# A change to a kernel

A Trainium2 kernel in raw Bass. Each change is traced through the code before it is run; then its result is given, and at the end why.

## The inputs

From the reference program:

~~~python
kernel_name = 'mk_xattn_ffn_d2_seqx_r4_53aaa3'
~~~

The reference program's inputs, by name, type and shape:

~~~text
x: float32 [4, 512, 256]
ctx_1024: float32 [4, 64, 256]
mask_1x1xSxS2_ik1: int32 [1, 1, 512, 64]
L0_xattn_tab_g: float32 [256]
L0_xattn_tab_b: float32 [256]
L0_xattn_vid_g: float32 [256]
L0_xattn_vid_b: float32 [256]
L0_xattn_Wq: float32 [256, 768]
L0_xattn_Wk: float32 [256, 768]
L0_xattn_Wv: float32 [256, 768]
L0_xattn_q_g: float32 [768]
L0_xattn_q_b: float32 [768]
L0_xattn_k_g: float32 [768]
L0_xattn_k_b: float32 [768]
L0_xattn_Wo: float32 [768, 256]
L0_xattn_bo: float32 [256]
L0_ffn_w1_w: float32 [1024, 256]
L0_ffn_w1_s: float32 [1024]
L0_ffn_w2_w: float32 [1024, 256]
L0_ffn_w2_s: float32 [1024]
L0_ffn_h1_w: float32 [1024, 1024]
L0_ffn_h1_s: float32 [1024]
L0_ffn_h2_w: float32 [1024, 1024]
L0_ffn_h2_s: float32 [1024]
L0_ffn_w3_w: float32 [256, 1024]
L0_ffn_w3_s: float32 [256]
L1_xattn_Wq: float32 [256, 256]
L1_xattn_bq: float32 [256]
L1_xattn_Wk: float32 [256, 256]
L1_xattn_bk: float32 [256]
L1_xattn_Wv: float32 [256, 256]
L1_xattn_bv: float32 [256]
L1_xattn_Wo: float32 [256, 256]
L1_xattn_bo: float32 [256]
L1_ffn_gate_w: float32 [256, 8]
L1_ffn_gate_b: float32 [8]
L1_ffn_w1: float32 [8, 256, 1024]
L1_ffn_b1: float32 [8, 1024]
L1_ffn_w2: float32 [8, 1024, 256]
L1_ffn_b2: float32 [8, 256]
~~~

## The kernel

This version passes the check below. Parts that the changes do not touch are left out, as marked.

~~~python
from contextlib import ExitStack
import numpy as np
import concourse.bass as bass
from concourse import mybir
F32 = mybir.dt.float32
F32R = mybir.dt.float32r
I32 = mybir.dt.int32
U32 = mybir.dt.uint32
ALU = mybir.AluOpType
ACT = mybir.ActivationFunctionType
AX = mybir.AxisListType
P = 128
B, S, D = 4, 512, 256
KEYS = 64
ROWS = B * KEYS
TT = S // P
NT = B * TT
KD = D // P
H0, DH0 = 12, 64
INNER = H0 * DH0
PAIRS = H0 // 2
HALF = INNER // 2
HP = H0 // 2
# ... lines 24 to 27 left out
HID = 1024
KH = HID // P
# ... lines 30 to 34 left out
for _name, _n in (("vid_g", KD), ("vid_b", KD), ("tab_g", KD), ("tab_b", KD), ("q_g", PAIRS), ("q_b", PAIRS),
                  ("k_g", PAIRS), ("k_b", PAIRS), ("bq", KD), ("bk", KD), ("w1_s", KH), ("w2_s", KH),
                  ("h1_s", KH), ("h2_s", KH)):
    COLS[_name] = NCOLS
    NCOLS += _n
ROW_AT, NROWS = {}, 0
for _name, _n in (("bo0", D), ("s3", D), ("bv", D), ("bo1", D), ("gate_b", E)):
    ROW_AT[_name] = NROWS
    NROWS += _n
CONST_AT, NCONST = {}, 0
for _name, _n in (("ident", P), ("before", P), ("ones", P), ("kmask", G1), ("vmask", TT * P), ("down", E),
# ... lines 46 to 53 stand in the diff
def after(eng, sem, turn, per_turn, n):
    eng.wait_ge(sem, turn * per_turn + (n + 1))
class Order:
    def __init__(self, eng, sem, turn=None, per_turn=0):
        self.eng, self.sem, self.turn, self.per_turn, self.n = eng, sem, turn, per_turn, 0
    def mark(self, ins):
        ins.then_inc(self.sem, 1)
        self.n += 1
    def join(self):
        if self.turn is None:
            self.eng.wait_ge(self.sem, self.n)
        else:
            after(self.eng, self.sem, self.turn, self.per_turn, self.n)
    def step(self, ins):
        self.mark(ins)
        self.join()
    def end(self):
        assert self.n == self.per_turn, (self.n, self.per_turn)
def build(nc, x, ctxt, mask, cols_d, rows_d, const_d, wk0_d, wv0_d, wq0_d, wo0_d, wk1_d, wv1_d, wq1_d, wo1_d,
          fw1_d, fw2_d, fh1_d, fh2_d, fw3_d, gate_w_d, ew1_d, eb1_d, ew2_d, eb2_d, sorted_x, sorted_y, ffn_copy, out):
    top = ExitStack()
    with top:
        base = -(-nc.sbuf_base // 128) * 128
        def at(name, shape, kb, dt=F32):
            return nc.alloc_sbuf_tensor_at(name, shape, dt, offset=base + int(kb * 1024))
        def sem(name):
            return top.enter_context(nc.semaphore(name))
        x_res = at("x_res", [P, NT, D], 0)
# ... lines 82 to 86 left out
        rstd = at("rstd", [P, NT], 21.4375)
# ... lines 88 to 94 left out
        head_sum = at("head_sum", [P, TT, H1], 26.5)
        k1T = at("k1T", [P, NG1, ROWS], 27)
        v1 = at("v1", [P, B, D], 29)
# ... lines 98 to 100 left out
        keep = at("keep", [P, TT, KEYS], 205.5)
        fill = at("fill", [P, TT, KEYS], 206.5)
        x_in = at("x_in", [P, TT, D], 199.5)
        fw1 = at("fw1", [P, KD, HID], 37.5)
        fw2 = at("fw2", [P, KD, HID], 45.5)
        fh1 = at("fh1", [P, KH, HID], 53.5)
        fw3 = at("fw3", [P, KH, D], 85.5)
        fh2 = at("fh2", [P, KH, HID], 93.5)
        v0 = at("v0", [P, B, INNER], 93.5)
        k0T = at("k0T", [P, PAIRS, ROWS], 105.5)
        wq0 = at("wq0", [P, KD, INNER], 111.5)
# ... lines 112 to 124 stand in the diff
        wv1 = at("wv1", [P, KD, D], 143.5)
        c_raw = at("c_raw", [P, 2, D], 145.5)
        ctx_norm = at("ctx_norm", [P, 2, D], 147.5)
        kvT = at("kvT", [P, KD, ROWS], 149.5)
        kvT2 = at("kvT2", [P, KD, B, 2, KEYS], 151.5)
        cT = at("cT", [P, KD, ROWS], 155.5)
        cT2 = at("cT2", [P, KD, B, 2, KEYS], 157.5)
        k_norm = at("k_norm", [P, 2, INNER], 161.5)
        mask_i = at("mask_i", [P, TT, KEYS], 167.5, I32)
        zeros = at("zeros", [P, D], 168.5)
        f_ha = [at("f_ha_" + n, [P, KH, S], kb, F32R) for n, kb in (("hi", 125.5), ("lo", 141.5))]
        f_hb = [at("f_hb_" + n, [P, KH, S], kb, F32R) for n, kb in (("hi", 157.5), ("lo", 173.5))]
        f_xT = [at("f_xT_" + n, [P, KD, S], kb, F32R) for n, kb in (("hi", 157.5), ("lo", 161.5))]
        f_raw = at("f_raw", [P, 3, S], 189.5)
        any_bits = at("any_bits", [P, KD * HID + KH * HID // 2 + KH * D // 2], 125.5, I32)
        f_tmp = at("f_tmp", [P, 2, D], 195.5)
        f_new = at("f_new", [P, 2, D], 197.5)
        c_tok = at("c_tok", [P, TT, H1, KEYS], 127.5)
        c_pT = at("c_pT", [P, PAIRS1, S], 143.5)
        c_xT = at("c_xT", [P, KD, S], 159.5)
        c_tmp = at("c_tmp", [P, 2, D], 163.5)
        k1_blocks = at("k1_blocks", [P, NG1, G1, KEYS], 181.5)
# ... lines 147 to 149 left out
        c_new = at("c_new", [P, 2, D], 197.5)
# ... lines 151 to 182 left out
        ps = top.enter_context(nc.psum_tensor("ps", [P, 8, 512], F32))
        def con(name, n):
            return const[:, CONST_AT[name]:CONST_AT[name] + n]
        def col(name, i=0):
            return cols[:, COLS[name] + i:COLS[name] + i + 1]
        def row(name, n=D):
            return rows[:, ROW_AT[name]:ROW_AT[name] + n]
        ident = con("ident", P)
        x_tiles = x.rearrange("b (j p) d -> p (b j) d", p=P)
        out_tiles = out.rearrange("b (j p) d -> p (b j) d", p=P)
        ld_small, ld_kv, ld_x, ld_attn, ld_ffn, ld_h2 = (sem(n) for n in (
            "ld_small", "ld_kv", "ld_x", "ld_attn", "ld_ffn", "ld_h2"))
        zero_filled, ffn_copied = sem("zero_filled"), sem("ffn_copied")
        loop_sems = []
# ... lines 197 to 206 stand in the diff
                                         "y_taken", "var", "norm", "dve"))
        f_bits_sum, f_bits_or, f_checked, f_check_own = (sem("f_" + n) for n in ("bits_sum", "bits_or", "checked",
                                                                                 "check_own"))
        c_tp_full, c_tp_out, c_q_full, c_q_out, c_s_full, c_s_taken, c_pv_full, c_pv_out, c_wo_full, c_wo_taken, \
            c_sub, c_exp, c_prob, c_blocks, c_var, c_norm, c_rows, c_dve = (loop_sem("c_" + n) for n in (
                "tp_full", "tp_out", "q_full", "q_out", "s_full", "s_taken", "pv_full", "pv_out", "wo_full",
                "wo_taken", "sub", "exp", "prob", "blocks", "var", "norm", "rows", "dve"))
        e_tp_full, e_xT, e_up_full, e_pre, e_h, e_ht_full, e_hT, e_down_full, e_y_out, e_y_free = (
            loop_sem("e_" + n) for n in ("tp_full", "xT", "up_full", "pre", "h", "ht_full", "hT", "down_full",
# ... lines 216 to 218 left out
        def moments(order, i, chunks):
            nc.vector.nop(nofuse=True)
            for c, chunk in enumerate(chunks):
                order.mark(nc.vector.bn_stats(stats[:, i, 6 * c:6 * c + 6], chunk))
            order.join()
            nc.vector.nop(nofuse=True)
            order.step(nc.vector.bn_aggr(mean_var[:, i, :], stats[:, i, 0:6 * len(chunks)]))
        def add_eps(i, n=1):
            return nc.vector.tensor_scalar_add(var_eps[:, i:i + n], mean_var[:, i:i + n, 1], EPS)
        def rstd_pow(i, n=1):
            return nc.gpsimd.tensor_tensor(rstd[:, i:i + n], var_eps[:, i:i + n], con("minus_half", n), ALU.pow)
        def center_scale(dst, src, i):
            return nc.vector.tensor_scalar(dst, src, mean_var[:, i, 0:1], rstd[:, i:i + 1], ALU.subtract, ALU.mult)
        p_var, p_rstd, p_cnorm, p_knorm, p_pe, p_act, p_v1, p_dve, p_zero = (sem("p_" + n) for n in (
            "var", "rstd", "cnorm", "knorm", "pe", "act", "v1", "dve", "zero"))
        with nc.Block() as block:
            @block.sync
            def _(sp):
# ... lines 237 to 240 left out
                for dst, src in ((wv0, wv0_d), (wk0, wk0_d), (wk1, wk1_d), (wv1, wv1_d)):
                    sp.dma_start(dst[:], src).then_inc(ld_kv, 16)
                sp.dma_start(mask_i[:], mask.rearrange("a b (j p) k -> p (a b j) k", p=P)).then_inc(ld_kv, 16)
                sp.dma_start(x_res[:], x_tiles).then_inc(ld_x, 16)
                for dst, src in ((wq0, wq0_d), (wo0, wo0_d), (wq1, wq1_d), (wo1, wo1_d), (gate_w, gate_w_d)):
                    sp.dma_start(dst[:], src).then_inc(ld_attn, 16)
                for dst, src in zip(ffn_copy, (fw1_d, fw2_d, fh1_d, fw3_d, fh2_d)):
                    sp.dma_start(dst, src).then_inc(ffn_copied, 16)
                sp.wait_ge(ffn_copied, 16 * 5)
                for dst, src in zip((fw1, fw2, fh1, fw3), ffn_copy):
                    sp.dma_start(dst[:], src).then_inc(ld_ffn, 16)
                sp.wait_ge(p_zero, 3)
                sp.dma_start(sorted_x.rearrange("(t p) d -> p t d", p=P),
                             zeros[:].unsqueeze(1).broadcast_to([P, MT, D])).then_inc(zero_filled, 16)
                sp.wait_ge(zero_filled, 16)
            @block.gpsimd
            def _(pool):
# ... lines 258 to 262 left out
                pool.memset(k0_blocks[:], 0.0).then_inc(p_zero, 1)
                pool.memset(v0_blocks[:], 0.0).then_inc(p_zero, 1)
                pool.wait_ge(ld_small, 64)
                for n, (i, m) in enumerate(((0, 2), (2, 1), (3, 1), (0, NT), (0, NT))):
                    pool.wait_ge(p_var, n + 1)
                    rstd_pow(i, m).then_inc(p_rstd, 1)
            @block.vector
            def _(dve):
# ... lines 271 to 274 left out
                add_eps(0, 2).then_inc(p_var, 1)
# ... lines 276 to 279 left out
                for i in range(2):
                    center_scale(ctx_norm[:, i, :], c_raw[:, i, :], i).then_inc(p_cnorm, 1)
# ... lines 282 to 285 left out
                for r in range(2):
                    dve.wait_ge(p_pe, 9 + r)
                    banks = [ps[:, 2 * r + h, 0:HALF] for h in range(2)]
                    moments(order, 2 + r, banks)
                    add_eps(2 + r).then_inc(p_var, 1)
                    dve.wait_ge(p_rstd, 2 + r)
                    center_scale(k_norm[:, r, :].rearrange("p (h n) -> p h n", h=2),
                                 ps[:, 2 * r:2 * r + 2, 0:HALF], 2 + r).then_inc(p_knorm, 1)
# ... lines 294 to 298 left out
                for n, src in ((0, x_res), (1, xn)):
# ... lines 300 to 305 left out
                    add_eps(0, NT).then_inc(p_var, 1)
# ... lines 307 to 360 left out
            def _(act):
                for n, (bank, one, two) in enumerate(((0, kvT, kvT2), (2, cT, cT2))):
                    for k in range(KD):
                        act.wait_ge(p_pe, 2 * n + k + 1)
                        src = ps[:, bank + k, 0:ROWS]
                        how = dict(scale=col("tab_g", k), bias=col("tab_b", k)) if n == 0 else {}
                        nc.scalar.activation(one[:, k, :], src, ACT.Identity, **how).then_inc(p_act, 1)
                        twice = src.rearrange("p (b s) -> p b s", b=B)
                        for half in range(2):
                            ins = nc.scalar.activation(two[:, k, :, half, :], twice, ACT.Identity, **how)
                        ins.then_inc(p_act, 1)
                for b in range(B):
                    act.wait_ge(p_pe, 5 + b)
                    nc.scalar.activation(v0[:, b, :].rearrange("p (h n) -> p h n", h=2),
                                         ps[:, 4 + 2 * (b % 2):6 + 2 * (b % 2), 0:HALF], ACT.Identity)\
                        .then_inc(p_act, 1)
                for o in range(NG1):
                    act.wait_ge(p_pe, 11 + o)
                    nc.scalar.activation(k1T[:, o, :], ps[:, 4 + 2 * o, 0:ROWS], ACT.Identity, bias=col("bk", o))\
                        .then_inc(p_act, 1)
                for g in range(PAIRS):
# ... lines 382 to 404 stand in the diff
            pool.tensor_copy(mean_all[:, bass.ts(turn, TT)], mean_var[:, 0:TT, 0]).then_inc(norm, 1)
        def normalise(pool, dst, batch, done, done_turn, per_turn, first):
            def wide(ap):
                return ap.unsqueeze(2).broadcast_to([P, TT, D])
            pool.nop(nofuse=True)
            pool.tensor_tensor(dst, x_res[:, bass.ts(batch, TT), :], wide(mean_all[:, bass.ts(batch, TT)]),
                               ALU.subtract).then_inc(done, 1)
# ... lines 412 to 544 stand in the diff
                        order.step(nc.vector.tensor_reduce(top_.rearrange("p (h n) -> p h n", h=2), banks, AX.X,
                                                           ALU.max))
                        for h in range(2):
                            ins = nc.vector.tensor_tensor(
                                a_tok[:, j, h * HALF:(h + 1) * HALF].rearrange("p (n k) -> p n k", k=KEYS),
                                banks[:, h], top_[:, h * HP:(h + 1) * HP].unsqueeze(2).broadcast_to([P, HP, KEYS]),
# ... lines 551 to 573 stand in the diff
            n -= RING
            if n < 0:
                after(pe, f_y_taken, turn, TT, 0)
            elif n < 2 * KH:
                after(pe, *((f_up_taken, turn, KH) if n % 2 else (f_act_out, turn, F_HID)), n // 2 + 1)
            elif n < 4 * KH:
                after(pe, f_act_out, turn, F_HID, KH + n - 2 * KH + 1)
            else:
                after(pe, f_y_taken, turn, TT, n - 4 * KH + 1)
        F_MM = 4 * KH + TT
        with nc.Block() as block:
            @block.sync
            def _(sp):
                sp.dma_start(fh2[:], ffn_copy[4]).then_inc(ld_h2, 16)
# ... lines 588 to 594 stand in the diff
            def _(pe):
                def product(exact, out, w, x, w_at, x_at, signal, swap=False, ready=None):
                    n = w.shape[1]
                    def passes(one_pass):
                        for k in range(n):
                            if ready is not None:
# ... lines 601 to 620 left out
                with pe.Fori(0, B) as i:
                    first = pe.value_load(inexact[0:1, 0:1])
# ... lines 623 to 648 left out
            def _(act):
                with act.Fori(0, B) as i:
                    for k in range(KD):
                        after(act, f_tp_full, i, KD, k + 1)
                        nc.scalar.activation(f_xT[0][:, k, :], ps[:, k, :], ACT.Identity).then_inc(f_x_hi, 1)
                    for m in range(F_HID):
# ... lines 655 to 658 left out
                        nc.scalar.activation(f_raw[:, m % 3, :], ps[:, ring_bank(n), :],
                                             ACT.Silu if m < KH else ACT.Gelu,
                                             scale=col(("w1_s", "h1_s", "h2_s")[m // KH], o)).then_inc(f_act_out, 1)
            @block.vector
            def _(dve):
                order = Order(dve, f_check_own)
                for c, weights in enumerate(((fw1, fw2, fh1, fw3), (fh2,))):
# ... lines 666 to 679 left out
                    order.step(nc.vector.tensor_scalar(any_bits[:, 0:used], any_bits[:, 0:used], 0xFFF, None,
                                                       ALU.bitwise_and))
                    nc.vector.tensor_reduce(weight_bits_f[:, c:c + 1], any_bits[:, 0:used], AX.X, ALU.max)\
# ... lines 683 to 685 left out
                with dve.Fori(0, B) as i:
                    order = Order(dve, f_dve, i, F_HID + 3 * TT)
# ... lines 688 to 691 left out
                    for m in range(F_HID):
                        o = m % KH
                        raw = f_raw[:, m % 3, :]
                        if m < KH:
                            after(dve, f_mm_full, i, F_MM, 2 * o + 2)
                            after(dve, f_act_out, i, F_HID, m + 1)
                            nc.vector.scalar_tensor_tensor(raw, ps[:, ring_bank(2 * o + 1), :], col("w2_s", o), raw,
                                                           ALU.mult, ALU.mult).then_inc(f_up_taken, 1)
                            after(dve, f_up_taken, i, KH, o + 1)
                        else:
                            after(dve, f_act_out, i, F_HID, m + 1)
# ... lines 703 to 710 stand in the diff
            @block.sync
            def _(sp):
                sp.dma_start(ew1[:], ew1_d.rearrange("e p k n -> p e k n")).then_inc(ld_ew, 16)
                sp.dma_start(ew2[:, 0:EARLY], ew2_d[0:EARLY].rearrange("e p k n -> p e k n")).then_inc(ld_ew, 16)
            @block.gpsimd
            def _(pool):
                pool.sem_inc(c_in, 2)
                with pool.Fori(0, B) as i:
                    after(pool, c_pv_full, i, NG1, 0)
                    pool.nop(nofuse=True)
                    for o in range(NG1):
                        pool.tensor_tensor(k1_blocks[:, o],
                                           k1T[:, o, bass.ts(i, KEYS)].unsqueeze(1).broadcast_to([P, G1, KEYS]),
                                           con("kmask", G1).unsqueeze(2).broadcast_to([P, G1, KEYS]), ALU.mult)\
                            .then_inc(c_blocks, 1)
                        pool.tensor_tensor(v1_blocks[:, o * TT:(o + 1) * TT, :],
# ... lines 727 to 733 stand in the diff
            @block.tensor
            def _(pe):
                with pe.Fori(0, B) as i:
                    after(pe, c_in, i, 2, 2)
                    after(pe, c_tp_out, i, C_TP, 0)
                    for k in range(KD):
                        for j in range(TT):
                            ins = nc.tensor.transpose(ps[:, k, j * P:(j + 1) * P], x_in[:, j, k * P:(k + 1) * P],
                                                      ident)
                        ins.then_inc(c_tp_full, 1)
                    after(pe, c_tp_out, i, C_TP, KD)
                    after(pe, c_wo_taken, i, TT, 0)
# ... lines 746 to 775 left out
                    for j in range(TT):
# ... lines 777 to 780 left out
                        ins.then_inc(c_wo_full, 1)
            @block.scalar
            def _(act):
                with act.Fori(0, B) as i:
                    for k in range(KD):
                        after(act, c_tp_full, i, C_TP, k + 1)
                        nc.scalar.activation(c_xT[:, k, :], ps[:, k, :], ACT.Identity).then_inc(c_tp_out, 1)
                    for o in range(NG1):
                        after(act, c_q_full, i, NG1, o + 1)
                        nc.scalar.activation(c_qT[:, o, :], ps[:, 6 + o, :], ACT.Identity, scale=DH1 ** -0.5,
                                             bias=scaled[:, 2 * PAIRS + o:2 * PAIRS + o + 1]).then_inc(c_q_out, 1)
# ... lines 792 to 794 left out
                    for g in range(PAIRS1):
                        after(act, c_tp_full, i, C_TP, KD + g + 1)
                        nc.scalar.activation(c_pT[:, g, :], ps[:, g % 2, :], ACT.Identity).then_inc(c_tp_out, 1)
                    for o in range(NG1):
                        after(act, c_pv_full, i, NG1, o + 1)
                        nc.scalar.activation(c_oT[:, o, :], ps[:, 6 + o, :], ACT.Identity).then_inc(c_pv_out, 1)
            @block.vector
            def _(dve):
                with dve.Fori(0, B) as i:
                    order = Order(dve, c_dve, i, 8 * TT)
                    def subtract_max(j):
                        after(dve, c_s_full, i, TT, j + 1)
                        mask_row = keep[:, j:j + 1, :].broadcast_to([P, G1, KEYS])
                        for o in range(NG1):
                            ins = nc.vector.tensor_tensor(
                                c_tok[:, j, o * G1:(o + 1) * G1, :],
                                ps[:, 2 + 2 * (j % 2) + o, :].rearrange("p (g k) -> p g k", k=KEYS), mask_row,
                                ALU.mult)
# ... lines 813 to 817 left out
                        order.step(nc.vector.tensor_tensor(c_tok[:, j], c_tok[:, j],
                                                           fill[:, j:j + 1, :].broadcast_to([P, H1, KEYS]), ALU.add))
                        top_ = head_max[:, j, :]
                        order.step(nc.vector.tensor_reduce(top_, c_tok[:, j], AX.X, ALU.max))
                        nc.vector.tensor_tensor(c_tok[:, j], c_tok[:, j],
                                                top_.unsqueeze(2).broadcast_to([P, H1, KEYS]), ALU.subtract)\
                            .then_inc(c_sub, 1)
                    def divide(j):
                        after(dve, c_exp, i, TT, j + 1)
                        sums = head_sum[:, j, :]
                        order.step(nc.vector.tensor_reduce(sums, c_tok[:, j], AX.X, ALU.add))
                        order.step(nc.vector.reciprocal(sums, sums))
                        nc.vector.tensor_tensor(c_tok[:, j], c_tok[:, j],
                                                sums.unsqueeze(2).broadcast_to([P, H1, KEYS]), ALU.mult)\
                            .then_inc(c_prob, 1)
                    subtract_max(0)
                    for j in range(TT):
# ... lines 835 to 842 stand in the diff
                             "scattered", "gathered", "combined", "stored"))
        with nc.Block() as block:
            @block.sync
            def _(sp):
                sp.dma_start(ew2[:, EARLY:E], ew2_d[EARLY:E].rearrange("e p k n -> p e k n")).then_inc(ld_ew, 16)
                sp.wait_ge(scattered, 16 * NT)
                sp.wait_ge(expert_ready, 1)
                with sp.Fori(0, MT // TURN) as i:
                    for u in range(TURN):
                        t = i * TURN + u
                        e = sp.value_load(expert[0:1, bass.ts(t, 1)], min_val=0, max_val=E - 1)
                        after(sp, e_y_out, i, TURN, u)
                        for dst, src in ((xs[:, u, :], sorted_x[bass.ts(t, P), :]),
                                         (eb1[:, u, :], eb1_d[bass.ts(e, 1), :].broadcast_to([P, HID])),
                                         (eb2[:, u, :], eb2_d[bass.ts(e, 1), :].broadcast_to([P, D]))):
                            sp.dma_start(dst, src).then_inc(e_loaded[u], 16)
                for b in range(B):
                    sp.wait_ge(combined, TT * (b + 1))
                    sp.dma_start(out_tiles[:, b * TT:(b + 1) * TT, :], x_res[:, b * TT:(b + 1) * TT, :])\
                        .then_inc(stored, 16)
                sp.wait_ge(stored, 16 * B)
            @block.gpsimd
            def _(pool):
# ... lines 866 to 869 left out
                with pool.Fori(0, MT // TURN) as i:
                    for u in range(TURN):
                        after(pool, e_y_out, i, TURN, TURN + u)
                        pool.dma_start(sorted_y[bass.ts(i * TURN + u, P), :], ys[:, u, :]).then_inc(e_stored, 16)
# ... lines 874 to 899 left out
                nc.tensor.matmul(ps[:, 3, 0:P], con("before", P), hot, start=True, stop=True).then_inc(g_mm, 1)
# ... lines 901 to 955 left out
            def _(act):
                for b in range(B):
                    for k in range(KD):
# ... lines 959 to 961 left out
                        nc.scalar.activation(g_xT[:, b % 2, k, :], ps[:, k, :], ACT.Identity).then_inc(g_out, 1)
                act.wait_ge(g_v, 1)
                nc.scalar.activation(g_e[:], g_e[:], ACT.Exp).then_inc(g_act, 1)
                with act.Fori(0, MT // TURN) as i:
                    for u in range(TURN):
                        for h in range(2):
                            after(act, e_pre, i, 2 * TURN, 2 * u + h + 1)
                            half = h_tok[:, u % 2, h * S:(h + 1) * S]
                            nc.scalar.activation(half, half, ACT.Gelu).then_inc(e_h, 1)
            @block.vector
            def _(dve):
# ... lines 973 to 975 left out
                dve.wait_ge(g_mm, B)
# ... lines 977 to 991 left out
                dve.wait_ge(g_mm, B + 2)
# ... lines 993 to 1024 left out
                def biased(i, v):
                    for h in range(2):
                        after(dve, e_up_full, i, 2 * TURN, 2 * v + h + 1)
                        nc.vector.tensor_tensor(h_tok[:, v % 2, h * S:(h + 1) * S], ps[:, 2 + 2 * (v % 2) + h, :],
                                                eb1[:, v % TURN, h * S:(h + 1) * S], ALU.add).then_inc(e_pre, 1)
                def tile(i, u, more=True):
# ... lines 1031 to 1040 left out
                    nc.vector.tensor_tensor(ys[:, u, :], ps[:, 1, 0:D], eb2[:, u, :], ALU.add).then_inc(e_y_out, 1)
# ... lines 1042 to 1049 left out
                for t in range(NT):
                    nc.vector.scalar_tensor_tensor(x_res[:, t, :], y_back[:, t, :], weight[:, t:t + 1], x_res[:, t, :],
                                                   ALU.mult, ALU.add).then_inc(combined, 1)
# ... lines 1053 to 1105 left out
~~~

## The check

Each version is built for the chip and then run in the instruction-level simulator with its race detector on. The run must end, and the outputs must be finite and agree with the reference within bounds. A version can fail by a data race, a semaphore race, a deadlock, NaN or inf, wrong values, a read of memory that it has not written, or a refusal by the build. The simulator fills memory that was never written with NaN and refuses most reads of bytes that still belong to an earlier tile.

## Change 1, to the kernel above

~~~diff
--- before.py
+++ after.py
@@ -46,8 +46,6 @@
                   ("full", NT), ("tile_no", MT), ("minus_half", NT)):
     CONST_AT[_name] = NCONST
     NCONST += _n
-A_TP = KD + 2 * PAIRS
-A_MM = 2 * TT
 C_TP = KD + PAIRS1
 F_HID = 3 * KH
 RING = 6
@@ -112,13 +110,14 @@
         wo0 = at("wo0", [P, PAIRS, D], 117.5)
         k0_blocks = at("k0_blocks", [P, PAIRS, P], 123.5)
         v0_blocks = at("v0_blocks", [P, PAIRS, P], 126.5)
-        a_tok = at("a_tok", [P, TT, INNER], 129.5)
+        a_q = at("a_q", [P, TT, INNER], 129.5)
+        a_tok = at("a_tok", [P, TT, INNER], 141.5)
         a_feat = at("a_feat", [P, PAIRS, S], 153.5)
         a_pT = at("a_pT", [P, PAIRS, S], 165.5)
         a_xT = at("a_xT", [P, KD, S], 177.5)
         a_tmp = at("a_tmp", [P, 2, D], 181.5)
         xn = at("xn", [P, NT, D], 183.5)
-        a_new = at("a_new", [P, 2, D], 149.5)
+        a_new = at("a_new", [P, 2, D], 203.5)
         wk0 = at("wk0", [P, KD, INNER], 129.5)
         wv0 = at("wv0", [P, KD, INNER], 135.5)
         wk1 = at("wk1", [P, KD, D], 141.5)
@@ -197,10 +196,12 @@
         def loop_sem(name):
             loop_sems.append(sem(name))
             return loop_sems[-1]
-        a_tp_full, a_tp_out, a_mm_full, a_mm_taken, a_pv_full, a_pv_out, a_wo_full, a_wo_taken, a_exp, a_prob, \
-            a_blocks, a_var, a_rstd, a_norm, a_dve = (loop_sem("a_" + n) for n in (
-                "tp_full", "tp_out", "mm_full", "mm_taken", "pv_full", "pv_out", "wo_full", "wo_taken", "exp",
-                "prob", "blocks", "var", "rstd", "norm", "dve"))
+        a_x_full, a_x_out, a_q_full, a_q_taken, a_qT_full, a_qT_out, a_s_full, a_s_taken, a_pT_full, a_pT_out, \
+            a_pv_full, a_pv_out, a_wo_full, a_wo_taken, a_exp, a_inv, a_prob, a_keys, a_values, a_q_var, a_q_rstd, \
+            a_var, a_norm, a_q_dve, a_s_dve, a_r_dve = (loop_sem("a_" + n) for n in (
+                "x_full", "x_out", "q_full", "q_taken", "qT_full", "qT_out", "s_full", "s_taken", "pT_full",
+                "pT_out", "pv_full", "pv_out", "wo_full", "wo_taken", "exp", "inv", "prob", "keys", "values",
+                "q_var", "q_rstd", "var", "norm", "q_dve", "s_dve", "r_dve"))
         a_in, f_in, c_in, a_kept, f_kept, c_kept = (loop_sem(n + m) for m in ("_in", "_kept") for n in "afc")
         f_tp_full, f_x_hi, f_x_lo, f_mm_full, f_act_out, f_up_taken, f_split, f_y_taken, f_var, f_norm, f_dve = (
             loop_sem("f_" + n) for n in ("tp_full", "x_hi", "x_lo", "mm_full", "act_out", "up_taken", "split",
@@ -382,23 +383,24 @@
                     act.wait_ge(p_pe, 17 + g)
                     nc.scalar.activation(k0T[:, g, :], ps[:, 4 + 2 * (g % 2), 0:ROWS], ACT.Identity,
                                          scale=col("k_g", g), bias=col("k_b", g)).then_inc(p_act, 1)
-        def add_residual(dve, order, turn, full, taken, var, kept, banks, tmp, new, scale=None, bias=None):
-            for j in range(TT):
-                after(dve, full[0], turn, full[1], full[2] + j + 1)
-                by, op = (bias, ALU.add) if scale is None else (scale, ALU.mult)
-                nc.vector.tensor_tensor(tmp[:, j % 2, :], ps[:, banks[j], 0:D], by, op).then_inc(taken[0], 1)
-                after(dve, taken[0], turn, taken[1], taken[2] + j + 1)
-                after(dve, kept, turn, TT, max(j - 1, 0))
-                order.step(nc.vector.tensor_tensor(
-                    new[:, j % 2, :], x_res[:, bass.ts(turn * TT + j, 1), :].rearrange("p a d -> p (a d)"),
-                    tmp[:, j % 2, :], ALU.add))
-                moments(order, j, [new[:, j % 2, :]])
-                add_eps(j).then_inc(var, 1)
-        def keep_rows(pool, turn, var, per_turn, first, kept, new, norm):
-            for j in range(TT):
-                after(pool, var, turn, per_turn, first + j + 1)
-                pool.tensor_copy(x_res[:, bass.ts(turn * TT + j, 1), :], new[:, j % 2:j % 2 + 1, :])\
-                    .then_inc(kept, 1)
+        def residual_tile(dve, order, turn, j, full, taken, var, kept, norm, bank, tmp, new, scale=None,
+                          bias=None):
+            after(dve, full[0], turn, full[1], full[2] + j + 1)
+            by, op = (bias, ALU.add) if scale is None else (scale, ALU.mult)
+            nc.vector.tensor_tensor(tmp[:, j % 2, :], ps[:, bank, 0:D], by, op).then_inc(taken, 1)
+            after(dve, taken, turn, TT, j + 1)
+            after(dve, kept, turn, TT, max(j - 1, 0))
+            if j == 0:
+                after(dve, norm, turn, 2, 0)
+            order.step(nc.vector.tensor_tensor(
+                new[:, j % 2, :], x_res[:, bass.ts(turn * TT + j, 1), :].rearrange("p a d -> p (a d)"),
+                tmp[:, j % 2, :], ALU.add))
+            moments(order, j, [new[:, j % 2, :]])
+            add_eps(j).then_inc(var, 1)
+        def keep_tile(pool, turn, j, var, kept, new):
+            after(pool, var, turn, TT, j + 1)
+            pool.tensor_copy(x_res[:, bass.ts(turn * TT + j, 1), :], new[:, j % 2:j % 2 + 1, :]).then_inc(kept, 1)
+        def keep_moments(pool, turn, norm):
             pool.nop(nofuse=True)
             nc.gpsimd.tensor_tensor(rstd_all[:, bass.ts(turn, TT)], var_eps[:, 0:TT], con("minus_half", TT),
                                     ALU.pow).then_inc(norm, 1)
@@ -412,133 +414,200 @@
             after(pool, done, done_turn, per_turn, first + 1)
             pool.nop(nofuse=True)
             pool.tensor_tensor(dst, dst, wide(rstd_all[:, bass.ts(batch, TT)]), ALU.mult).then_inc(done, 1)
-        A_DVE = TT * 3 + TT * 4 + TT * 3
         with nc.Block() as block:
             @block.gpsimd
             def _(pool):
-                with pool.Fori(0, B) as i:
-                    after(pool, a_tp_full, i, A_TP, 0)
-                    pool.tensor_copy(x_in[:], xn[:, bass.ts(i, TT), :]).then_inc(a_in, 1)
-                    after(pool, a_pv_full, i, PAIRS, 0)
-                    after(pool, a_in, i, 1, 1)
+                def rows_in(b, n):
+                    after(pool, a_x_full, n, KD, 0)
+                    after(pool, a_in, n, 1, 0)
+                    pool.tensor_copy(x_in[:], xn[:, bass.ts(b, TT), :]).then_inc(a_in, 1)
+                def keys(b):
+                    after(pool, a_s_full, b, TT, 0)
                     for h in range(2):
                         half = slice(h * DH0, (h + 1) * DH0)
-                        if h:
-                            after(pool, a_blocks, i, 4, 2)
-                        pool.tensor_copy(k0_blocks[half, :, half], k0T[half, :, bass.ts(i, KEYS)])\
-                            .then_inc(a_blocks, 1)
-                        after(pool, a_blocks, i, 4, 2 * h + 1)
+                        after(pool, a_keys, b, 2, h)
+                        pool.tensor_copy(k0_blocks[half, :, half], k0T[half, :, bass.ts(b, KEYS)])\
+                            .then_inc(a_keys, 1)
+                    after(pool, a_keys, b, 2, 2)
+                def values(b):
+                    after(pool, a_pv_full, b, PAIRS, 0)
+                    for h in range(2):
+                        half = slice(h * DH0, (h + 1) * DH0)
+                        after(pool, a_values, b, 2, h)
                         pool.tensor_copy(v0_blocks[half, :, half],
-                                         v0[half, bass.ts(i, 1), :].rearrange("p a (g c) -> p (a g) c", g=PAIRS)[
-                                             :, :, half]).then_inc(a_blocks, 1)
-                    after(pool, a_blocks, i, 4, 4)
-                    for j in range(TT):
-                        after(pool, a_var, i, 2 * TT, j + 1)
-                        rstd_pow(TT + j).then_inc(a_rstd, 1)
-                    keep_rows(pool, i, a_var, 2 * TT, TT, a_kept, a_new, a_norm)
+                                         v0[half, bass.ts(b, 1), :].rearrange("p a (g c) -> p (a g) c", g=PAIRS)[
+                                             :, :, half]).then_inc(a_values, 1)
+                    after(pool, a_values, b, 2, 2)
+                def q_rstd(b):
+                    for j in range(TT):
+                        after(pool, a_q_var, b, TT, j + 1)
+                        rstd_pow(TT + j).then_inc(a_q_rstd, 1)
+                def divide(b, j):
+                    after(pool, a_inv, b, TT, j + 1)
+                    heads = a_tok[:, j, :].rearrange("p (n k) -> p n k", k=KEYS)
+                    nc.gpsimd.tensor_tensor(
+                        heads, heads, head_sum[:, j, 0:H0].unsqueeze(2).broadcast_to([P, H0, KEYS]), ALU.mult)\
+                        .then_inc(a_prob, 1)
+                def turn(b, first=False, last=False):
+                    values(b)
+                    for j in range(TT):
+                        divide(b, j)
+                        if j and not first:
+                            keep_tile(pool, b - 1, j - 1, a_var, a_kept, a_new)
+                    if not first:
+                        keep_tile(pool, b - 1, TT - 1, a_var, a_kept, a_new)
+                        keep_moments(pool, b - 1, a_norm)
+                    if not last:
+                        q_rstd(b + 1)
+                        keys(b + 1)
+                        rows_in((b + 2) % B, b + 2)
+                rows_in(0, 0)
+                keys(0)
+                q_rstd(0)
+                rows_in(1, 1)
+                turn(0, first=True)
+                with pool.Fori(1, B - 1) as i:
+                    turn(i)
+                turn(B - 1, last=True)
+                for j in range(TT):
+                    keep_tile(pool, B - 1, j, a_var, a_kept, a_new)
+                keep_moments(pool, B - 1, a_norm)
                 pool.wait_ge(a_norm, 2 * B + 1)
+                pool.wait_ge(a_in, B + 2)
                 normalise(pool, x_in[:], 0, f_in, 0, 2, 0)
             @block.tensor
             def _(pe):
-                pe.wait_ge(ld_attn, 80)
-                with pe.Fori(0, B) as i:
-                    after(pe, a_in, i, 1, 1)
-                    after(pe, a_tp_out, i, A_TP, 0)
+                def project(b):
+                    after(pe, a_in, b, 1, 1)
+                    after(pe, a_qT_out, b, PAIRS, 0)
                     for k in range(KD):
                         for j in range(TT):
                             ins = nc.tensor.transpose(ps[:, k, j * P:(j + 1) * P], x_in[:, j, k * P:(k + 1) * P],
                                                       ident)
-                        ins.then_inc(a_tp_full, 1)
-                    after(pe, a_tp_out, i, A_TP, KD)
-                    after(pe, a_mm_taken, i, A_MM, 0)
-                    for j in range(TT):
-                        if j >= 2:
-                            after(pe, a_mm_taken, i, A_MM, j - 1)
+                        ins.then_inc(a_x_full, 1)
+                    after(pe, a_x_out, b, KD, KD)
+                    for j in range(TT):
+                        after(pe, *((a_s_taken, b, TT, j - 1) if j < 2 else (a_q_taken, b, TT, j - 1)))
                         for h in range(2):
                             for k in range(KD):
                                 ins = nc.tensor.matmul(ps[:, 2 + 2 * (j % 2) + h, 0:HALF],
                                                        a_xT[:, k, j * P:(j + 1) * P],
                                                        wq0[:, k, h * HALF:(h + 1) * HALF],
                                                        start=(k == 0), stop=(k == KD - 1))
-                        ins.then_inc(a_mm_full, 1)
-                    after(pe, a_mm_taken, i, A_MM, TT)
+                        ins.then_inc(a_q_full, 1)
+                def transposed(b, src, full, out):
                     for g in range(PAIRS):
-                        after(pe, a_tp_out, i, A_TP, KD + g - 1)
+                        if g >= 2:
+                            after(pe, out, b, PAIRS, g - 1)
                         for j in range(TT):
-                            ins = nc.tensor.transpose(ps[:, g % 2, j * P:(j + 1) * P],
-                                                      a_tok[:, j, g * P:(g + 1) * P], ident)
-                        ins.then_inc(a_tp_full, 1)
-                    after(pe, a_tp_out, i, A_TP, KD + PAIRS)
-                    after(pe, a_blocks, i, 4, 4)
-                    for j in range(TT):
-                        after(pe, a_mm_taken, i, A_MM, TT + j - 1)
+                            ins = nc.tensor.transpose(ps[:, g % 2, j * P:(j + 1) * P], src[:, j, g * P:(g + 1) * P],
+                                                      ident)
+                        ins.then_inc(full, 1)
+                def queries(b):
+                    after(pe, a_q_taken, b, TT, TT)
+                    transposed(b, a_q, a_qT_full, a_qT_out)
+                def scores(b):
+                    after(pe, a_qT_out, b, PAIRS, PAIRS)
+                    after(pe, a_keys, b, 2, 2)
+                    for j in range(TT):
+                        if j >= 2:
+                            after(pe, a_s_taken, b, TT, j - 1)
                         for g in range(PAIRS):
                             ins = nc.tensor.matmul(
                                 ps[:, 2 + 2 * (j % 2) + g // 3, (g % 3) * P:(g % 3 + 1) * P],
                                 a_feat[:, g, j * P:(j + 1) * P], k0_blocks[:, g, :], start=True, stop=True)
-                        ins.then_inc(a_mm_full, 1)
-                    after(pe, a_prob, i, TT, TT)
+                        ins.then_inc(a_s_full, 1)
+                def heads(b):
+                    after(pe, a_prob, b, TT, TT)
+                    transposed(b, a_tok, a_pT_full, a_pT_out)
+                    after(pe, a_wo_taken, b, TT, 0)
+                    after(pe, a_values, b, 2, 2)
                     for g in range(PAIRS):
-                        after(pe, a_tp_out, i, A_TP, KD + PAIRS + g - 1)
-                        for j in range(TT):
-                            ins = nc.tensor.transpose(ps[:, g % 2, j * P:(j + 1) * P],
-                                                      a_tok[:, j, g * P:(g + 1) * P], ident)
-                        ins.then_inc(a_tp_full, 1)
-                    after(pe, a_wo_taken, i, TT, 0)
-                    for g in range(PAIRS):
-                        after(pe, a_tp_out, i, A_TP, KD + PAIRS + g + 1)
-                        after(pe, a_pv_out, i, PAIRS, max(g - 1, 0))
+                        after(pe, a_pT_out, b, PAIRS, g + 1)
+                        if g >= 2:
+                            after(pe, a_pv_out, b, PAIRS, g - 1)
                         nc.tensor.matmul(ps[:, 6 + g % 2, :], v0_blocks[:, g, :], a_pT[:, g, :],
                                          start=True, stop=True).then_inc(a_pv_full, 1)
-                    after(pe, a_pv_out, i, PAIRS, PAIRS)
-                    for j in range(TT):
-                        after(pe, a_wo_taken, i, TT, max(j - 1, 0))
+                def output(b):
+                    after(pe, a_pv_out, b, PAIRS, PAIRS)
+                    for j in range(TT):
+                        if j >= 2:
+                            after(pe, a_wo_taken, b, TT, j - 1)
                         for g in range(PAIRS):
-                            ins = nc.tensor.matmul(ps[:, 7 - j % 2, 0:D], a_feat[:, g, j * P:(j + 1) * P],
+                            ins = nc.tensor.matmul(ps[:, 7 - j % 2, 0:D], a_pT[:, g, j * P:(j + 1) * P],
                                                    wo0[:, g, :], start=(g == 0), stop=(g == PAIRS - 1))
                         ins.then_inc(a_wo_full, 1)
+                def turn(b, first=False, last=False):
+                    scores(b)
+                    if not first:
+                        output(b - 1)
+                    if not last:
+                        project(b + 1)
+                    heads(b)
+                    if not last:
+                        queries(b + 1)
+                pe.wait_ge(ld_attn, 80)
+                project(0)
+                queries(0)
+                turn(0, first=True)
+                with pe.Fori(1, B - 1) as i:
+                    turn(i)
+                turn(B - 1, last=True)
+                output(B - 1)
             @block.scalar
             def _(act):
-                with act.Fori(0, B) as i:
-                    for k in range(KD):
-                        after(act, a_tp_full, i, A_TP, k + 1)
+                def project(b):
+                    for k in range(KD):
+                        after(act, a_x_full, b, KD, k + 1)
                         nc.scalar.activation(a_xT[:, k, :], ps[:, k, :], ACT.Identity, scale=col("vid_g", k),
-                                             bias=col("vid_b", k)).then_inc(a_tp_out, 1)
+                                             bias=col("vid_b", k)).then_inc(a_x_out, 1)
+                def queries(b):
                     for g in range(PAIRS):
-                        after(act, a_tp_full, i, A_TP, KD + g + 1)
+                        after(act, a_qT_full, b, PAIRS, g + 1)
                         nc.scalar.activation(a_feat[:, g, :], ps[:, g % 2, :], ACT.Identity,
                                              scale=scaled[:, g:g + 1], bias=scaled[:, PAIRS + g:PAIRS + g + 1])\
-                            .then_inc(a_tp_out, 1)
-                    for j in range(TT):
-                        after(act, a_mm_taken, i, A_MM, TT + j + 1)
+                            .then_inc(a_qT_out, 1)
+                def turn(b, last=False):
+                    for j in range(TT):
+                        after(act, a_s_taken, b, TT, j + 1)
                         nc.scalar.activation(a_tok[:, j, :], a_tok[:, j, :], ACT.Exp).then_inc(a_exp, 1)
+                    if not last:
+                        project(b + 1)
                     for g in range(PAIRS):
-                        after(act, a_tp_full, i, A_TP, KD + PAIRS + g + 1)
-                        nc.scalar.activation(a_pT[:, g, :], ps[:, g % 2, :], ACT.Identity).then_inc(a_tp_out, 1)
+                        after(act, a_pT_full, b, PAIRS, g + 1)
+                        nc.scalar.activation(a_pT[:, g, :], ps[:, g % 2, :], ACT.Identity).then_inc(a_pT_out, 1)
                     for g in range(PAIRS):
-                        after(act, a_pv_full, i, PAIRS, g + 1)
-                        nc.scalar.activation(a_feat[:, g, :], ps[:, 6 + g % 2, :], ACT.Identity)\
+                        after(act, a_pv_full, b, PAIRS, g + 1)
+                        nc.scalar.activation(a_pT[:, g, :], ps[:, 6 + g % 2, :], ACT.Identity)\
                             .then_inc(a_pv_out, 1)
+                    if not last:
+                        queries(b + 1)
+                project(0)
+                queries(0)
+                with act.Fori(0, B - 1) as i:
+                    turn(i)
+                turn(B - 1, last=True)
             @block.vector
             def _(dve):
-                with dve.Fori(0, B) as i:
-                    order = Order(dve, a_dve, i, A_DVE)
+                def queries(b):
+                    order = Order(dve, a_q_dve, b, 3 * TT)
                     def q_moments(j):
-                        after(dve, a_mm_full, i, A_MM, j + 1)
+                        after(dve, a_q_full, b, TT, j + 1)
                         moments(order, TT + j, [ps[:, 2 + 2 * (j % 2) + h, 0:HALF] for h in range(2)])
-                        add_eps(TT + j).then_inc(a_var, 1)
-                    def q_norm(j):
-                        after(dve, a_rstd, i, TT, j + 1)
-                        center_scale(a_tok[:, j, :].rearrange("p (h n) -> p h n", h=2),
-                                     ps[:, 2 + 2 * (j % 2):4 + 2 * (j % 2), 0:HALF], TT + j)\
-                            .then_inc(a_mm_taken, 1)
+                        add_eps(TT + j).then_inc(a_q_var, 1)
                     q_moments(0)
                     for j in range(TT):
                         if j + 1 < TT:
                             q_moments(j + 1)
-                        q_norm(j)
+                        after(dve, a_q_rstd, b, TT, j + 1)
+                        center_scale(a_q[:, j, :].rearrange("p (h n) -> p h n", h=2),
+                                     ps[:, 2 + 2 * (j % 2):4 + 2 * (j % 2), 0:HALF], TT + j)\
+                            .then_inc(a_q_taken, 1)
+                    order.end()
+                def turn(b, first=False, last=False):
+                    order = Order(dve, a_s_dve, b, 3 * TT)
                     def subtract_max(j):
-                        after(dve, a_mm_full, i, A_MM, TT + j + 1)
+                        after(dve, a_s_full, b, TT, j + 1)
                         top_ = head_max[:, j, 0:H0]
                         banks = ps[:, 2 + 2 * (j % 2):4 + 2 * (j % 2), 0:HALF].rearrange(
                             "p h (n k) -> p h n k", k=KEYS)
@@ -551,23 +620,39 @@
                                 ALU.subtract)
                             if h == 0:
                                 order.mark(ins)
-                        ins.then_inc(a_mm_taken, 1)
-                    def divide(j):
-                        after(dve, a_exp, i, TT, j + 1)
+                        ins.then_inc(a_s_taken, 1)
+                    def invert_sum(j):
+                        after(dve, a_exp, b, TT, j + 1)
                         sums = head_sum[:, j, 0:H0]
-                        heads = a_tok[:, j, :].rearrange("p (n k) -> p n k", k=KEYS)
-                        order.step(nc.vector.tensor_reduce(sums, heads, AX.X, ALU.add))
-                        order.step(nc.vector.reciprocal(sums, sums))
-                        nc.vector.tensor_tensor(heads, heads, sums.unsqueeze(2).broadcast_to([P, H0, KEYS]), ALU.mult)\
-                            .then_inc(a_prob, 1)
+                        order.step(nc.vector.tensor_reduce(
+                            sums, a_tok[:, j, :].rearrange("p (n k) -> p n k", k=KEYS), AX.X, ALU.add))
+                        nc.vector.reciprocal(sums, sums).then_inc(a_inv, 1)
+                    rest = None if first else Order(dve, a_r_dve, b - 1, 3 * TT)
                     subtract_max(0)
                     for j in range(TT):
                         if j + 1 < TT:
                             subtract_max(j + 1)
-                        divide(j)
-                    add_residual(dve, order, i, (a_wo_full, TT, 0), (a_wo_taken, TT, 0), a_var, a_kept,
-                                 [7, 6, 7, 6], a_tmp, a_new, bias=row("bo0"))
+                        invert_sum(j)
+                        if j and not first:
+                            residual(rest, b - 1, j - 1)
+                    if not first:
+                        residual(rest, b - 1, TT - 1)
+                        rest.end()
                     order.end()
+                    if not last:
+                        queries(b + 1)
+                def residual(order, b, j):
+                    residual_tile(dve, order, b, j, (a_wo_full, TT, 0), a_wo_taken, a_var, a_kept, a_norm,
+                                  7 - j % 2, a_tmp, a_new, bias=row("bo0"))
+                queries(0)
+                turn(0, first=True)
+                with dve.Fori(1, B - 1) as i:
+                    turn(i)
+                turn(B - 1, last=True)
+                order = Order(dve, a_r_dve, B - 1, 3 * TT)
+                for j in range(TT):
+                    residual(order, B - 1, j)
+                order.end()
         def ring_bank(n):
             return 2 + n % RING
         def ring_free(pe, turn, n):
@@ -588,7 +673,9 @@
             @block.gpsimd
             def _(pool):
                 with pool.Fori(0, B) as i:
-                    keep_rows(pool, i, f_var, TT, 0, f_kept, f_new, f_norm)
+                    for j in range(TT):
+                        keep_tile(pool, i, j, f_var, f_kept, f_new)
+                    keep_moments(pool, i, f_norm)
                     after(pool, f_norm, i, 2, 2)
                     normalise(pool, x_in[:], (i + 1) % B, f_in, i + 1, 2, 0)
             @block.tensor
@@ -703,8 +790,9 @@
                         hi, lo = (part[:, o, :] for part in (f_hb if m // KH == 1 else f_ha))
                         order.step(nc.vector.tensor_copy(hi, raw))
                         nc.vector.tensor_tensor(lo, raw, hi.bitcast(F32), ALU.subtract).then_inc(f_split, 1)
-                    add_residual(dve, order, i, (f_mm_full, F_MM, 4 * KH), (f_y_taken, TT, 0), f_var, f_kept,
-                                 [ring_bank(4 * KH + j) for j in range(TT)], f_tmp, f_new, scale=row("s3"))
+                    for j in range(TT):
+                        residual_tile(dve, order, i, j, (f_mm_full, F_MM, 4 * KH), f_y_taken, f_var, f_kept,
+                                      f_norm, ring_bank(4 * KH + j), f_tmp, f_new, scale=row("s3"))
                     order.end()
         EARLY = 3
         with nc.Block() as block:
@@ -727,7 +815,9 @@
                                            v1[:, bass.ts(i, 1), o * P:(o + 1) * P].broadcast_to([P, TT, P]),
                                            con("vmask", TT * P).rearrange("p (a c) -> p a c", c=P), ALU.mult)\
                             .then_inc(c_blocks, 1)
-                    keep_rows(pool, i, c_var, TT, 0, c_kept, c_new, c_norm)
+                    for j in range(TT):
+                        keep_tile(pool, i, j, c_var, c_kept, c_new)
+                    keep_moments(pool, i, c_norm)
                     after(pool, c_norm, i, 2, 2)
                     normalise(pool, x_in[:], (i + 1) % B, c_in, i + 1, 2, 0)
                     normalise(pool, xn_e[:, bass.ts(i, TT), :], i, c_rows, i, 2, 0)
@@ -835,8 +925,9 @@
                         if j + 1 < TT:
                             subtract_max(j + 1)
                         divide(j)
-                    add_residual(dve, order, i, (c_wo_full, TT, 0), (c_wo_taken, TT, 0), c_var, c_kept,
-                                 [7, 6, 7, 6], c_tmp, c_new, bias=row("bo1"))
+                    for j in range(TT):
+                        residual_tile(dve, order, i, j, (c_wo_full, TT, 0), c_wo_taken, c_var, c_kept,
+                                      c_norm, 7 - j % 2, c_tmp, c_new, bias=row("bo1"))
                     order.end()
         g_tp, g_out, g_mm, g_v, g_act, g_dve, g_dve_own, slots_ready, expert_ready, scattered, gathered, combined, stored = (
             sem(n) for n in ("g_tp", "g_out", "g_mm", "g_v", "g_act", "g_dve", "g_dve_own", "slots_ready", "expert_ready",
~~~

### Trace

1. Hunks in order.
 - Constants: `A_TP`, `A_MM` go.
 - Layout: `a_q` added at 129.5, `a_tok` moved to 141.5, `a_new` to 203.5.
 - Semaphores: the 15 `a_` loop semaphores become 26.
 - Helpers: `add_residual`/`keep_rows` split into `residual_tile`, `keep_tile`, `keep_moments`, with a new wait on `norm`.
 - Attention block: all five engines rewritten as a pipeline over batches. `output(b-1)` and its residual run inside turn b. The softmax multiply moves from Vector to GpSimd. PV results go into `a_pT` rather than `a_feat`.
 - The f and c blocks call the split helpers.

2. Layout. `a_q` is 4*768*4 = 12288 bytes, so 129.5 to 141.5. `a_tok` is 141.5 to 153.5, where `a_feat` begins. `a_feat` ends at 165.5, `a_pT` at 177.5, `a_xT` at 181.5, `a_tmp` at 183.5, `xn` at 199.5, `x_in` at 203.5. `a_new` is 2 KiB, ending at 205.5 where `keep` begins. `v0_blocks` ends at 129.5. The printed tensors do not collide. Whether a left-out tensor lives at 203.5 is not visible. The old `wk0`, `wv0` area belongs to the preceding block.

3. Semaphore base. `after` waits for turn*per_turn + n + 1, and `pool.wait_ge(a_norm, 2 * B + 1)` shows that a loop semaphore starts at 1; the initialising lines are left out, but new names enter `loop_sems` the same way. So n counts increments, and n = -1 at turn 0 is a wait for 0.

4. PSUM banks 2 to 5. Does `project(b+1)` overwrite scores still being read? For j=0 the wait is `(a_s_taken, b+1, TT, -1)`, value 4(b+1), so 4b+3 increments: score tiles 0 to 2 are taken, and banks 2,3 last held tile 2. For j=1 all four are taken, freeing banks 4,5. For j=2, `a_q_taken` n=1 means q tile 0 is taken. `scores` follows `queries`, which waited for all q tiles; its own j=2 waits for one taken tile. Every reuse has its wait.

5. Banks 0 and 1. TensorE order in turn b is scores(b), output(b-1), project(b+1), heads(b), queries(b+1). `project(b+1)` waits for `a_qT_out` at (b+1)*6. Heads start after `a_x_out` is complete, or, in the last turn, after `scores` waited on `a_qT_out`. Queries(b+1) start after the PV loop waited for `a_pT_out` g+1 up to 6. Inside `transposed`, g=2 waits for one evacuation, that of g=0. No bank is shared by ScalarE and TensorE without a wait.

6. Banks 6 and 7. heads(b) waits `after(pe, a_wo_taken, b, TT, 0)`, so all residual tiles of b-1 have left. `output(b)` waits for all `a_pv_out`. Its tiles use 7,6,7,6, with j=2 waiting for one taken tile; Vector reads `7 - j % 2`, the same banks.

7. SBUF reuse.
 - `a_pT`: ScalarE overwrites slice g with the PV result after `a_pv_full` g+1, when the matmul has read it. The next heads(b+1) transposes come after output(b) on TensorE, and the Trainium skill's TensorE page says matmuls complete in program order, so `a_pT_full` implies output(b) has read.
 - `a_feat`: rewritten after `a_qT_full(b+1)`, behind scores(b).
 - `a_q`: rewritten after `a_q_full(b+1)`, behind queries(b) transposes.
 - `a_xT`: rewritten after `a_x_full(b+1)`, behind project(b) matmuls.

8. The softmax multiply on GpSimd. Who orders its in-place access to `a_tok`? Exp increments `a_exp`; Vector waits, reduces, joins, and `nc.vector.reciprocal(sums, sums).then_inc(a_inv, 1)`; GpSimd waits for `a_inv` j+1. Reduce's read and exp's write are therefore before it. Heads wait for `a_prob` 4. Next turn's `subtract_max` waits for `a_s_full(b+1)`, issued after heads(b), so `a_tok` and `head_sum` are both free by then. Operands are SBUF only, as GpSimd requires; `head_sum` per-tile width H1 is 16 (c_tok's 16 KiB extent), holding the 12 heads.

9. Order counts. Queries: two bn_stats plus one aggr, times 4 = 12 = 3*TT. Scores: one step and one mark in `subtract_max`, one step in `invert_sum`, 12. Residual: add, stats, aggr, 12. All `end()` asserts hold. The f count F_HID + 3*TT is unchanged by the split.

10. Statistics. Queries use rows 4 to 7 of `stats`, `mean_var`, `var_eps`; residuals use 0 to 3, so interleaving does not mix them. Could residual b overwrite rows that GpSimd still reads for b-1? `if j == 0: after(dve, norm, turn, 2, 0)` demands both increments of each earlier `keep_moments`. For rows 4 to 7, Vector waits `a_q_rstd` before leaving a batch. `a_new`: j=0 and 1 wait for all older copies, j=2 for one copy of this batch.

11. GpSimd block copies. `keys(b+1)` waits for `a_s_full` at (b+1)*4, so scores(b) have read `k0_blocks`. `values(b)` waits for `a_pv_full` at b*6. Each ends with a wait for its own two increments. `rows_in(b+2)` waits for project(b+1)'s `a_x_full`.

12. Deadlock, turn 0. GpSimd does rows 0, keys 0, four rstd, rows 1; project(0) needs rows 0 and q_rstd(0). Then values 0, divides, q_rstd(1). Vector reaches queries(1) after its four inversions; TensorE's project(1) needs only `x_in` of batch 1 and taken scores, before heads(0). No cycle.

13. Deadlock, turn 1. Vector: sm0, sm1, inv0, sm2, inv1, res0, sm3, inv2, res1, inv3, res2, res3. Scores tile 3 needs sm1. output(0) tile 2 needs res0 and tile 3 needs res1; res0 and res1 need output tiles 0 and 1 only. GpSimd: div0, div1, keep0, div2, keep1, div3, keep2, keep3. div3 sits behind keep1, which needs res1, which precedes inv3 on Vector. res2 needs keep0, and res3 needs keep1. ScalarE runs all exps before project(2). It progresses.

14. Last trips. The loop covers b=1,2. At b=2, `rows_in(4 % 4, 4)` copies an unused batch 0, so `a_in` reaches 1+5 = 6 = B+2, and `pool.wait_ge(a_in, B + 2)` orders it before `normalise`. TensorE finished reading `x_in` by the `a_x_full` 4*KD wait. `turn(B-1)` skips keys, project and queries on all engines. The tail runs output(3), residual(3) and keeps(3); residual(3,0) needs keep_moments(2), already in GpSimd's last turn. `a_norm` ends at 9.

15. f and c blocks. `residual_tile` uses `taken` with TT per turn, as before. The added norm wait at turn i needs `keep_moments(i-1)`, which GpSimd issues without depending on turn i. f banks come from the same `ring_bank(4 * KH + j)`. c banks stay 7,6,7,6.

16. Weighing. No printed ordering fails. The riskiest new access is GpSimd's in-place multiply on `a_tok` across turns, closed by `after(pe, a_prob, b, TT, TT)` with scores(b+1) issued behind heads(b). Residual doubts are the hidden layout near 203.5 and register demand in the larger loops. The forecast is a pass.

Verdict before the run: it passes the check (chance of passing: 83 in 100).

### Result

The version passed the check.

## Why change 1 passed

A near version failed with a data race:

~~~text
RaceCondition: Single-core race (core 0)
WRITE(mean_var_53) without proper synchronization with prior op READ(mean_var_53) which is Pool instruction #84, but this WRITE is only synchronized with Pool instructions through #82.
Prior Instruction I-832 :  PL TensorCopy out=[dt.float32@mean_all_57_set+8:[[16, 128], [1, 4]]] in=[dt.float32@mean_var_53_set:[[32, 128], [2, 4]]]  update:S[a_norm]++1
Current Instruction I-2053 : DVE BNStatsAggregate out=[dt.float32@mean_var_53_set:[[32, 128], [1, 2]]] in=[dt.float32@stats_52_set:[[192, 128], [1, 6]]]  update:S[a_r_dve]++1
~~~

From that version to this one:

~~~diff
--- before.py
+++ after.py
@@ -384,5 +384,6 @@
                     nc.scalar.activation(k0T[:, g, :], ps[:, 4 + 2 * (g % 2), 0:ROWS], ACT.Identity,
                                          scale=col("k_g", g), bias=col("k_b", g)).then_inc(p_act, 1)
-        def residual_tile(dve, order, turn, j, full, taken, var, kept, bank, tmp, new, scale=None, bias=None):
+        def residual_tile(dve, order, turn, j, full, taken, var, kept, norm, bank, tmp, new, scale=None,
+                          bias=None):
             after(dve, full[0], turn, full[1], full[2] + j + 1)
             by, op = (bias, ALU.add) if scale is None else (scale, ALU.mult)
@@ -390,4 +391,6 @@
             after(dve, taken, turn, TT, j + 1)
             after(dve, kept, turn, TT, max(j - 1, 0))
+            if j == 0:
+                after(dve, norm, turn, 2, 0)
             order.step(nc.vector.tensor_tensor(
                 new[:, j % 2, :], x_res[:, bass.ts(turn * TT + j, 1), :].rearrange("p a d -> p (a d)"),
@@ -640,6 +643,6 @@
                         queries(b + 1)
                 def residual(order, b, j):
-                    residual_tile(dve, order, b, j, (a_wo_full, TT, 0), a_wo_taken, a_var, a_kept, 7 - j % 2,
-                                  a_tmp, a_new, bias=row("bo0"))
+                    residual_tile(dve, order, b, j, (a_wo_full, TT, 0), a_wo_taken, a_var, a_kept, a_norm,
+                                  7 - j % 2, a_tmp, a_new, bias=row("bo0"))
                 queries(0)
                 turn(0, first=True)
@@ -790,5 +793,5 @@
                     for j in range(TT):
                         residual_tile(dve, order, i, j, (f_mm_full, F_MM, 4 * KH), f_y_taken, f_var, f_kept,
-                                      ring_bank(4 * KH + j), f_tmp, f_new, scale=row("s3"))
+                                      f_norm, ring_bank(4 * KH + j), f_tmp, f_new, scale=row("s3"))
                     order.end()
         EARLY = 3
@@ -924,6 +927,6 @@
                         divide(j)
                     for j in range(TT):
-                        residual_tile(dve, order, i, j, (c_wo_full, TT, 0), c_wo_taken, c_var, c_kept, 7 - j % 2,
-                                      c_tmp, c_new, bias=row("bo1"))
+                        residual_tile(dve, order, i, j, (c_wo_full, TT, 0), c_wo_taken, c_var, c_kept,
+                                      c_norm, 7 - j % 2, c_tmp, c_new, bias=row("bo1"))
                     order.end()
         g_tp, g_out, g_mm, g_v, g_act, g_dve, g_dve_own, slots_ready, expert_ready, scattered, gathered, combined, stored = (
~~~

The weak place is the moments buffer shared across batches. Residual tile j writes rows j of `stats`, `mean_var` and `var_eps` through `moments(order, j, ...)` and `add_eps(j)`. `keep_moments` reads `mean_var[:, 0:TT, 0]` and `var_eps[:, 0:TT]` on GpSimd. In the looped turns `queries(b)` has already waited for `a_q_rstd` increments that GpSimd issues after `keep_moments(b - 2)`, so `residual(rest, b - 1, 0)` comes behind those reads. `turn(B - 1, last=True)` skips `queries`, so the tail's `residual(order, B - 1, 0)` has no such wait behind `keep_moments(B - 2)`; the message's `mean_all_57_set+8` is batch 2, that is B - 2.

The wait on `kept` for j = 0 is turn*TT + 1, which covers the row copies of earlier batches, but those copies precede the two reads in `keep_moments`. So `kept` cannot order them. The new lines `if j == 0:` / `after(dve, norm, turn, 2, 0)` wait for 2*turn + 1, that is both `a_norm` increments of every earlier batch, before the first `bn_aggr` of the next.

The near version lacks exactly these lines and the `norm` argument. Its message names that pair: the Pool TensorCopy from `mean_var_53` into `mean_all_57` with `update:S[a_norm]++1`, against the Vector BNStatsAggregate with `update:S[a_r_dve]++1`, synchronized with Pool only through #82 while the read is #84. The rule comes from the code and the message: a wait on an earlier Pool instruction's increment does not cover a later one.

The trace in hindsight. The forecast was right. Step 10 decided it: it asked whether residual b could overwrite rows still read for b-1 and closed it with the norm wait, the line the near version lacked.

Step 8's width stands: `c_tok` runs from 127.5 to 143.5, 16 KiB for TT*H1*KEYS*4 = 1024*H1 bytes, so the layout bounds H1 at 16. Step 1 is false at "all five engines": the attention block has four, GpSimd, TensorE, ScalarE and Vector, and no sync part. Step 12 is false at "needs only `x_in` of batch 1 and taken scores": tiles 2 and 3 of `project(1)` also wait for `a_q_taken` of batch 1, so for Vector's `queries(1)` and GpSimd's `q_rstd(1)`. Those come after the inversions and divides of batch 0, which do not need `heads(0)`, so there is still no cycle.

Steps 2 and 3 rested on left-out lines: the layout near 203.5 and the semaphores' starting value. The pass settles the layout doubt and the register doubt of step 16 for the build and simulator; chip not run.

To carry over. When a residual stage is pipelined across batches, check that the wait before rewriting shared statistics counts the last reader on the other engine, not an earlier copy on that engine's queue.
